# A change to a kernel

A Trainium2 kernel in raw Bass. Each change is traced through the code before it is run; then its result is given, and at the end why.

## The inputs

From the reference program:

~~~python
kernel_name = 'mk_rec_standalone_d1_rec_r8_67ad18'
~~~

The reference program's inputs, by name, type and shape:

~~~text
r_coords: float32 [2048, 10, 2]
r_region_idx: int32 [2048, 10]
r_poi_idx: int32 [2048, 10]
r_car_idx: int32 [2048]
r_week_idx: int32 [2048]
r_time_idx: int32 [2048]
L0_rec_region_tbl: float32 [1250, 8]
L0_rec_poi_tbl: float32 [64, 4]
L0_rec_car_tbl: float32 [62500, 16]
L0_rec_week_tbl: float32 [7, 3]
L0_rec_time_tbl: float32 [1440, 8]
L0_rec_W_rp: float32 [12, 32]
L0_rec_b_rp: float32 [32]
L0_rec_W_co: float32 [2, 8]
L0_rec_b_co: float32 [8]
L0_rec_conv_w: float32 [3, 40, 32]
L0_rec_conv_b: float32 [32]
L0_rec_Wih0: float32 [1024, 59]
L0_rec_Whh0: float32 [1024, 256]
L0_rec_bih0: float32 [1024]
L0_rec_bhh0: float32 [1024]
L0_rec_Wih1: float32 [1024, 256]
L0_rec_Whh1: float32 [1024, 256]
L0_rec_bih1: float32 [1024]
L0_rec_bhh1: float32 [1024]
L0_rec_W1: float32 [256, 512]
L0_rec_b1: float32 [512]
L0_rec_W2: float32 [512, 1024]
L0_rec_b2: float32 [1024]
L0_rec_W3: float32 [1024, 512]
L0_rec_b3: float32 [512]
~~~

## The kernel

This version passes the check below. Parts that the changes do not touch are left out, as marked.

~~~python
from contextlib import ExitStack
import concourse.bass as bass
from concourse import mybir
F32 = mybir.dt.float32
F32R = mybir.dt.float32r
F16 = mybir.dt.float16
BF16 = mybir.dt.bfloat16
I32 = mybir.dt.int32
ALU = mybir.AluOpType
ACT = mybir.ActivationFunctionType
AX = mybir.AxisListType
P = 128
NCOL = 512
GATE_I, GATE_F, GATE_G, GATE_O = range(4)
GATE_ORDER = (GATE_I, GATE_G, GATE_F, GATE_O)
HI, LO = 0, 1
DMA = 16
# ... lines 18 to 22 left out
PAIR = 2
PAIR_WIN = 4
# ... lines 25 to 30 stand in the diff
    def __init__(self, layer, t, counts, bank0, before, slots=None, first=False, last=False, batch=None,
                 x_part=None):
        self.layer, self.t, self.first, self.last = layer, t, first, last
# ... lines 34 to 36 left out
        self.opening = False
        self.follows_opening = False
        self.opens_f = layer == 0 and isinstance(t, int) and t == 1
        self.tile, self.half, self.rec, self.split = counts
        self.bank0 = bank0
        self.before = before
        self.read_slot, self.write_slot = slots if slots else ((t + 1) % 2, t % 2)
        self.gates = [g for g in GATE_ORDER if not (first and g == GATE_F)]
    def place(self, j, g):
        return j * len(self.gates) + self.gates.index(g)
    def bank(self, j, g):
# ... lines 48 to 62 left out
    return Cell(layer, t, base.counts(layer, t), bank0, before, first=(t == 0), last=(layer == 1 and t == last_t),
                batch=base.batch, x_part=x_part)
def opening_cells(steps):
    base = Base(0, steps, plain)
    first = make_cell(base, 0, 0, 0, None, steps - 1)
    first.opening = True
    second = make_cell(base, 0, 1, 6 % 4, (0, base.tile(1)), steps - 1)
    second.x_part = None
    second.follows_opening = True
    return (first, second) + early_cells(base, steps - 1)
def early_cells(base, last_t):
    bank = 14 % 4
# ... lines 75 to 81 left out
    def cell(base, layer, t, bank0, before):
        return "cell", make_cell(base, layer, t, bank0, before, last_t)
# ... lines 84 to 86 left out
        bank = (14 + 6) % 4
# ... lines 88 to 96 left out
            yield "cell", Cell(0, t, (tile + 8, half + 2, rec + 2, half + 2), bank, (1, tile), slots=(odd, even),
                               batch=n, x_part=2)
            yield "cell", Cell(1, None, (tile, half, rec, rec + 2), bank, (0, tile + 16), slots=(even, odd))
# ... lines 100 to 111 left out
        before = (0, base.tiles + tiles)
# ... lines 113 to 133 left out
def build(nc, d):
    B, T, _ = d["r_coords"].shape
    REG, D_REG = d["region_tbl"].shape
    POI, D_POI = d["poi_tbl"].shape
    CAR, D_CAR = d["car_tbl"].shape
    WEEK, D_WEEK = d["week_tbl"].shape
# ... lines 140 to 142 left out
    TAPS, D_NV, D_CONV = d["conv_w"].shape
    D_FEAT = D_REG + D_POI + 2
    D_EMB = D_CAR + D_WEEK + D_TIME
    D_X = D_CONV + D_EMB
    GATES, H = d["Whh0"].shape
    HK = H // P
    M = GATES // P
    D1, D2, D3 = d["W1"].shape[1], d["W2"].shape[1], d["W3"].shape[1]
    K1, K2, O = D1 // P, D2 // P, D3 // P
    STEPS = T - TAPS + 1
    NB = B // NCOL
    GR = NCOL // P
    TT = P // D_CONV
    CH = STEPS // TT
    WIN = (TT + TAPS - 1)
    KF = WIN * D_FEAT
    KP = PAIR_WIN * D_FEAT
    Q = 32
    HALF = NCOL // 2
# ... lines 162 to 167 left out
    with ExitStack() as ctx:
        def sb(name, shape, dt, stack=ctx):
            return stack.enter_context(nc.sbuf_tensor(name, shape, dt))
        def sem(name):
            return ctx.enter_context(nc.semaphore(name))
# ... lines 173 to 182 left out
        feat_t = sb("feat_t", [KF, CH, NCOL], F32)
# ... lines 184 to 189 left out
        emb_in = sb("emb_in", [P, NCOL], F32R)
        wx_rep = sb("wx_rep", [P, M, 7, Q], F32)
        wx = sb("wx", [3 * Q, GATES], F32R)
        we = sb("we", [P, GATES], F32R)
        wh = sb("wh", [P, 3, 2, HK, GATES], F16)
        w_head = sb("w_head", [P, 2, HK, D3], F32R)
# ... lines 196 to 201 left out
        ident = sb("ident", [P, P], F32)
# ... lines 203 to 211 left out
        with ExitStack() as early:
            PAD = (WIN - TAPS) * D_FEAT
            proj_nat = sb("proj_nat", [BIAS_AT + 1, TAPS * D_NV + 1], F32, early)
            proj_t = sb("proj_t", [TAPS * D_NV, PAD + TAPS * D_FEAT + PAD], F32, early)
            proj_bias = sb("proj_bias", [TAPS * D_NV + 1, 1], F32, early)
            conv_w = sb("conv_w", [TAPS * D_NV + 1, TT, D_CONV], F32, early)
# ... lines 218 to 223 stand in the diff
            poi_rest = sb("poi_rest", [P, 2, D_POI], F32, early)
            poi_part = sb("poi_part", [P, 3, D_POI], BF16, early)
            poi_block = sb("poi_block", [P, SIDES, 3, D_POI], BF16, early)
            poi_number = sb("poi_number", [P, 1], F32, early)
# ... lines 228 to 236 left out
        x_in = sb("x_in", [3 * Q, STEPS, NCOL], F32R)
        emb_gates = sb("emb_gates", [P, M, NCOL], F32)
# ... lines 239 to 244 left out
        with ExitStack() as before_layer0:
            w2 = sb("w2", [P, K1, D2], F32, before_layer0)
            w1_nat = sb("w1_nat", [P, HK, D1], F32, before_layer0)
            w1_t = sb("w1_t", [P, K1, H + 1], F32, before_layer0)
# ... lines 249 to 253 left out
        with ExitStack() as before_layer1:
            w_nat.extend(sb(f"w_nat{i}", [P, M, H], F32, before_layer1) for i in (1, 2))
            w12_t = sb("w12_t", [P, K2, H + 1], F32, before_layer1)
        layer_buffers(1)
        with ExitStack() as before_head:
            w3 = sb("w3", [P, K2, D3], F32, before_head)
        h_last = sb("h_last", [P, 2, HK, NCOL], F32R)
        y = sb("y", [P, GR, D3], F32)
        acc = ctx.enter_context(nc.psum_tensor("acc", [P, 4, NCOL], F32))
        aux = ctx.enter_context(nc.psum_tensor("aux", [P, 4, NCOL], F32))
# ... lines 264 to 267 left out
        wx_in = sem("wx_in")
# ... lines 269 to 275 stand in the diff
        zeroed, proj_zeroed, proj_t_zeroed, block_zeroed = (sem("zeroed"), sem("proj_zeroed"), sem("proj_t_zeroed"),
# ... lines 277 to 292 left out
        wh_acc, wh_hi_put, wh_lo_put = sem("wh_acc"), sem("wh_hi_put"), sem("wh_lo_put")
        wx_copied = sem("wx_copied")
        wx_acc, wx_hi_put, wx_lo_put = sem("wx_acc"), sem("wx_hi_put"), sem("wx_lo_put")
        emb_copied = sem("emb_copied")
# ... lines 297 to 303 stand in the diff
        one_ready, head_sum_step, head_bias_acc, head_bias_put = (sem("one_ready"), sem("head_sum_step"),
                                                                  sem("head_bias_acc"), sem("head_bias_put"))
        coords_first_put = sem("coords_first_put")
        first_turned, first_turned_put = sem("first_turned"), sem("first_turned_put")
# ... lines 308 to 314 stand in the diff
        x_put = [sem("x0_put"), sem("x1_put"), sem("x2_put")]
# ... lines 316 to 318 left out
        gate_acc, gate_act = both("gate_acc"), both("gate_act")
        gate_sum = sem("gate_sum")
        ig_done, fc_done, c_done, tanh_c_done = both("ig_done"), both("fc_done"), both("c_done"), both("tanh_c_done")
        h_full_done, h_hi_done, h_done = both("h_full_done"), both("h_hi_done"), both("h_done")
# ... lines 323 to 340 stand in the diff
        def x_count(part, n):
            return ((n * 3 + HALVES_DMAS) * DMA, (n * 3 * (TT - 1) + PAIR * HALVES_DMAS) * DMA,
                    (n + 1) * (3 * TT * DMA))[part]
# ... lines 344 to 352 left out
        def put_x(eng, t, rows, chunk_cols, cols, put):
            for q, part in enumerate((conv_hi, conv_lo, conv_hi)):
                eng.dma_start(x_in[q * Q:(q + 1) * Q, t, cols].bitcast(F32),
                              part[rows, :, :].rearrange("p c n -> p (c n)")[:, chunk_cols].bitcast(F32)
                              ).then_inc(put, DMA)
# ... lines 358 to 365 left out
        def _(sp):
            def load(out, src, loaded):
                sp.dma_start(out, src, allow_slow_non_contiguous=True).then_inc(loaded, DMA)
            def rows_of(k, begin, end):
# ... lines 370 to 382 stand in the diff
                load(proj_nat[row:row + D_REG + D_POI, col:col + D_RP], d["W_rp"], proj_in)
                load(proj_nat[row + D_REG + D_POI:row + D_FEAT, col + D_RP:col + D_NV], d["W_co"], proj_in)
            bias_row = proj_nat[BIAS_AT:BIAS_AT + 1, 0:TAPS * D_NV].rearrange("a (k c) -> a k c", k=TAPS)
            load(bias_row[:, :, 0:D_RP], d["b_rp"].rearrange("(a k c) -> a k c", a=1, k=1)
# ... lines 387 to 433 left out
        def _(pool):
# ... lines 435 to 468 left out
            for n in range(NB):
# ... lines 470 to 523 left out
                else:
                    for c in range(CH):
                        pool.wait_ge(turned[c], n)
                    if n == 1:
                        pool.wait_ge(later_coords_in, DMA)
# ... lines 529 to 533 left out
                    rows = GR * (2 + 2 * WIN)
# ... lines 535 to 542 left out
        def _(act):
            def load(out, src, loaded):
                act.dma_start(out, src, allow_slow_non_contiguous=True).then_inc(loaded, DMA)
# ... lines 546 to 552 stand in the diff
            load(poi_flat[:, :], d["r_poi_idx"][0:NCOL, :].rearrange("b t -> (b t)").rearrange("(r n) -> r n", n=NCOL),
                 poi_flat_in)
            for side in range(SIDES):
                load(poi_tbl[side * POI:(side + 1) * POI, :], d["poi_tbl"], poi_tbl_in)
            def put_proj():
# ... lines 558 to 561 left out
                nc.scalar.copy(proj_bias[:, :], aux[0:TAPS * D_NV + 1, 1, BIAS_AT:BIAS_AT + 1]).then_inc(proj_put, 1)
# ... lines 563 to 568 left out
            def repeat_wx():
                act.wait_ge(wx_scaled, 1)
                for k, first_col, copies, width in ((0, 0, 3, D_CONV), (3, D_CONV, 4, D_EMB)):
                    nc.scalar.copy(wx_rep[:, :, k:k + copies, 0:width],
                                   wx_nat[:, :, first_col:first_col + width].unsqueeze(2)
                                   .to_broadcast([P, M, copies, width])).then_inc(wx_copied, 1)
            def put_w12(m):
                bank = acc[:, (m + 2) % 4, :]
                act.wait_ge(w12_acc, m + 1)
                nc.scalar.copy(w12_t[:, m, :], bank[:, 0:H + 1]).then_inc(w12_put, 1)
# ... lines 579 to 584 left out
            def put_wx_hi():
                for b in range(4):
                    act.wait_ge(wx_acc, b + 1)
                    out, rows = (wx, 3 * Q) if b < 2 else (we, 4 * Q)
                    nc.scalar.copy(out[0:rows, b % 2 * NCOL:(b % 2 + 1) * NCOL], aux[0:rows, WX_BANKS[b], :]
# ... lines 590 to 596 stand in the diff
            def elu_parts(chunk, cols):
                act.wait_ge(conv_acc, chunk + 1)
# ... lines 599 to 604 left out
                nc.scalar.activation(relu_part[:, cols], aux[:, 3, cols], ACT.Relu,
                                     bias=conv_bias[:, 0:1]).then_inc(relu_done, 1)
# ... lines 607 to 609 left out
            def emb_tanhs(n, source):
# ... lines 611 to 614 left out
                nc.scalar.activation(emb_in[:, :], source, ACT.Tanh).then_inc(emb_step, 1)
            def put_emb_gates(n, part):
                for i, (j, g, bank) in enumerate(EMB_PARTS[part]):
                    act.wait_ge(emb_gates_acc, n * M + EMB_BEFORE[part] + i + 1)
                    nc.scalar.copy(emb_gates[:, g * HK + j, :], aux[:, bank, :]).then_inc(emb_gates_put, 1)
            def cell_acts(s):
                layer = s.layer
                for j in range(HK):
                    if layer == 1:
# ... lines 624 to 630 stand in the diff
                            act.wait_ge(gate_acc[layer], count)
                            source = acc[:, s.bank(j, g), :]
                        m = g * HK + j
                        nc.scalar.activation(gates[layer][:, j, g, :], source,
                                             ACT.Tanh if g == GATE_G else ACT.Sigmoid,
                                             bias=gate_bias[:, layer, m:m + 1],
                                             scale=unscale[:, layer, m:m + 1]).then_inc(gate_act[layer], 1)
# ... lines 638 to 643 stand in the diff
                               acc[:, b, :].rearrange("p (k a) -> p k a", k=2)).then_inc(w1_put, 1)
# ... lines 645 to 654 left out
            act.wait_ge(coords_in, DMA)
# ... lines 656 to 659 left out
            put_turned(feat_t[0:KP, 0, :], acc[0:KP, 1, :], first_turned, 1, first_turned_put)
            put_wh_hi(0, 3, 4)
            elu_parts(0, slice(0, HALF))
# ... lines 663 to 678 stand in the diff
            second, *others = others
            cell_acts(second)
# ... lines 681 to 697 left out
        def _(dve):
# ... lines 699 to 703 left out
            nc.vector.memset(one_col[:, :], 1.0).then_inc(one_ready, 1)
# ... lines 705 to 710 stand in the diff
                raw, wrap = idx_raw[k][:, groups, :], idx_wrap[:, groups, :]
                nc.vector.tensor_scalar(wrap, raw, 0.0, float(rows), ALU.is_lt, ALU.mult).then_inc(idx_step, 1)
# ... lines 713 to 717 left out
            def small_indices():
                dve.wait_ge(small_idx_in, 3 * DMA)
# ... lines 720 to 731 left out
            def week_lookup():
                rows = [P, NB * GR, D_WEEK, WEEK]
                dve.wait_ge(small_put, 1)
                dve.wait_ge(week_number_ready, 1)
                nc.vector.tensor_tensor(week_hot[:, :, :], small_idx[:, DAY_AT:DAY_AT + NB * GR].unsqueeze(2)
                                        .to_broadcast([P, NB * GR, WEEK]),
                                        week_number[:, :].unsqueeze(1).to_broadcast([P, NB * GR, WEEK]),
                                        ALU.is_equal).then_inc(week_step, 1)
                dve.wait_ge(week_step, 1)
                dve.wait_ge(week_tbl_in, DMA)
                nc.vector.tensor_tensor(week_part[:, :, :, :], week_hot[:, :, :].unsqueeze(2).to_broadcast(rows),
                                        week_tbl[:, :, :].rearrange("p w d -> p d w").unsqueeze(1).to_broadcast(rows),
                                        ALU.mult).then_inc(week_step, 1)
                dve.wait_ge(week_step, 2)
                nc.vector.tensor_reduce(week_rows[:, :, :], week_part[:, :, :, :], AX.X, ALU.add
                                        ).then_inc(week_put, 1)
            def row_maxima(i):
                dve.wait_ge(w_in[i], DMA)
                nc.vector.tensor_reduce(row_max[:, i, :], w_nat[i][:, :, :], AX.X, ALU.max,
                                        apply_absolute_value=True).then_inc(row_max_done, 1)
# ... lines 752 to 782 left out
            def put_wx_lo():
                for b in range(4):
                    out, rows = (wx, 3 * Q) if b < 2 else (we, 4 * Q)
                    cols = slice(b % 2 * NCOL, (b % 2 + 1) * NCOL)
# ... lines 787 to 798 left out
            def add_biases():
# ... lines 800 to 802 left out
                nc.vector.tensor_copy(b2_col[:, :], aux[:, 3, 4 * M:BIASES]).then_inc(b2_put, 1)
# ... lines 804 to 806 left out
            def add_head_bias():
                dve.wait_ge(w12_put, K2)
                dve.wait_ge(b2_put, 1)
                nc.vector.tensor_tensor(b12[:, :], w12_t[:, :, H], b2_col[:, :], ALU.add).then_inc(b12_ready, 1)
            def sum_head_bias():
                dve.wait_ge(w3_in, DMA)
# ... lines 813 to 815 left out
                for k in range(1, K2):
                    dve.wait_ge(head_sum_step, k)
                    nc.vector.scalar_tensor_tensor(head_sum[:, :], w3[:, k, :], b12[:, k:k + 1], head_sum[:, :],
# ... lines 819 to 825 stand in the diff
                nc.vector.tensor_scalar(poi_wrap[:, :], poi_flat[:, :], 0.0, float(POI), ALU.is_lt, ALU.mult
                                        ).then_inc(poi_step, 1)
                dve.wait_ge(poi_step, 1)
                nc.vector.tensor_tensor(poi_wrap[:, :], poi_wrap[:, :], poi_flat[:, :], ALU.add).then_inc(poi_step, 1)
# ... lines 830 to 839 stand in the diff
            def poi_parts():
                dve.wait_ge(poi_tbl_in, SIDES * DMA)
                rest = poi_tbl
                for k in range(3):
                    nc.vector.tensor_copy(poi_part[:, k, :], rest[:, :] if k == 0 else poi_rest[:, k - 1, :]
                                          ).then_inc(poi_part_put, 1)
                    if k < 2:
                        dve.wait_ge(poi_part_put, k + 1)
                        nc.vector.tensor_tensor(poi_rest[:, k, :], rest[:, :] if k == 0 else poi_rest[:, k - 1, :],
                                                poi_part[:, k, :], ALU.subtract).then_inc(poi_part_step, 1)
                        dve.wait_ge(poi_part_step, k + 1)
                dve.wait_ge(block_zeroed, 1)
                dve.wait_ge(poi_part_put, 3)
                for side in range(SIDES):
                    rows = slice(side * POI, (side + 1) * POI)
                    nc.vector.tensor_copy(poi_block[rows, side, :, :], poi_part[rows, :, :]).then_inc(poi_block_put, 1)
            def put_poi():
                dve.wait_ge(poi_acc, 1)
                rows = aux[:, 2, 0:GR * T * 3 * D_POI].rearrange("p (r s q f) -> p r s q f", s=SIDES, q=3, f=D_POI)
                nc.vector.tensor_copy(poi_sum[:, :, :, :], rows[:, :, :, 2, :]).then_inc(poi_sum_step, 1)
# ... lines 860 to 905 left out
            def update_c(s, layer, j):
                tile = s.tile + j * len(s.gates)
                c = cell_c[layer][:, j, :]
                i_gate, f_gate, g_gate = (gates[layer][:, j, g, :] for g in (GATE_I, GATE_F, GATE_G))
                if layer == 0 and not s.first:
                    if s.opens_f:
                        dve.wait_ge(emb_gates_put, (s.batch + 1) * M)
                    for g in s.gates[0:-1]:
                        add_embeddings(s, j, g)
                dve.wait_ge(gate_act[layer], tile + 2)
                if s.first:
                    nc.vector.tensor_tensor(c, i_gate, g_gate, ALU.mult).then_inc(c_done[layer], 1)
                else:
                    nc.vector.tensor_tensor(ig[:, j, :], i_gate, g_gate, ALU.mult).then_inc(ig_done[layer], 1)
                if not s.first:
                    if layer == 0:
                        add_embeddings(s, j, GATE_O)
                    dve.wait_ge(gate_act[layer], tile + 3)
                    nc.vector.tensor_tensor(c, f_gate, c, ALU.mult).then_inc(fc_done[layer], 1)
                    dve.wait_ge(ig_done[layer], s.rec + (j + 1))
                    dve.wait_ge(fc_done[layer], s.rec + (j + 1))
                    nc.vector.tensor_tensor(c, c, ig[:, j, :], ALU.add).then_inc(c_done[layer], 1)
            def update_h(s, layer, j):
                split = s.split + j
                o_gate, th = gates[layer][:, j, GATE_O, :], tanh_c[layer][:, j, :]
                dve.wait_ge(gate_act[layer], s.tile + (j + 1) * len(s.gates))
                dve.wait_ge(tanh_c_done[layer], s.half + (j + 1))
                if s.last:
                    last = s.batch * HK + j
                    nc.vector.tensor_tensor(h_full[:, j, :], o_gate, th, ALU.mult).then_inc(last_step, 1)
                    dve.wait_ge(last_step, last * 2 + 1)
                    nc.vector.tensor_copy(h_last[:, HI, j, :], h_full[:, j, :]).then_inc(last_step, 1)
                    dve.wait_ge(last_step, last * 2 + 2)
                    nc.vector.tensor_tensor(h_last[:, LO, j, :], h_full[:, j, :], h_last[:, HI, j, :].bitcast(F32),
                                            ALU.subtract).then_inc(h_done[layer], 1)
                    return
                hi = h_part[layer][:, s.write_slot, HI, j, :]
                lo = h_part[layer][:, s.write_slot, LO, j, :]
                nc.vector.tensor_tensor(h_full[:, j, :], o_gate, th, ALU.mult).then_inc(h_full_done[layer], 1)
                nc.vector.tensor_tensor(hi, o_gate, th, ALU.mult).then_inc(h_hi_done[layer], 1)
# ... lines 946 to 951 stand in the diff
                    sums(s, 0)
                    if s.left is not None:
                        update_h(s.left, 1, 1)
                    update_c(s, layer, 0)
                    sums(s, 1)
                    update_c(s, layer, 1)
                    update_h(s, layer, 0)
                    update_h(s, layer, 1)
                elif layer == 0:
                    update_c(s, layer, 0)
                    update_c(s, layer, 1)
                    update_h(s, layer, 0)
                    update_h(s, layer, 1)
                else:
                    update_c(s, layer, 0)
                    update_h(s, layer, 0)
                    update_c(s, layer, 1)
                    if not s.leaves:
                        update_h(s, layer, 1)
# ... lines 971 to 985 stand in the diff
            row_scales(1)
# ... lines 987 to 1007 stand in the diff
            later = slice(GR, NB * GR)
            indices(1, "region", REG, later, (later_idx_in, 2 * DMA))
            cell(third)
# ... lines 1011 to 1016 left out
            dve.wait_ge(b3_in, DMA)
# ... lines 1018 to 1036 left out
                        nc.vector.tensor_tensor(y[:, g, :], aux[:, g, :], b_head[:, :], ALU.add
                                                ).then_inc(y_put, 1)
# ... lines 1039 to 1045 stand in the diff
                    mm = nc.tensor.matmul(acc[:, (m + 2) % 4, 0:H + 1], w2[:, k, m * P:(m + 1) * P], w1_t[:, k, :],
                                          start=(k == 0), stop=(k == K1 - 1))
                mm.then_inc(w12_acc, 1)
            def turn_wh(i, free, begin=0):
                for a, ready in enumerate(free, begin):
                    k, q = QUARTERS[a]
                    if a < 2:
                        pe.wait_ge(w_scaled[i], (a + 1) * (M // 2))
                    pe.wait_ge(*ready)
                    for b in range(4):
                        m = 4 * q + b
                        mm = nc.tensor.transpose(aux[:, WH_BANKS[i][a], b * P:(b + 1) * P],
                                                 w_nat[i][:, m, k * P:(k + 1) * P], ident[:, :])
                    mm.then_inc(wh_acc, 1)
            def turn_wx(free):
                pe.wait_ge(wx_copied, 3)
                for b in range(4):
                    first_copy, copies = (0, 3) if b < 2 else (3, 4)
                    pe.wait_ge(*free[b])
                    for i in range(4):
                        m = b % 2 * 4 + i
                        mm = nc.tensor.transpose(aux[0:copies * Q, WX_BANKS[b], i * P:(i + 1) * P],
# ... lines 1068 to 1074 left out
            def turn_proj():
                rows, cols = BIAS_AT + 1, TAPS * D_NV + 1
# ... lines 1077 to 1083 left out
            def band():
                pe.wait_ge(proj_put, 2)
                pe.wait_ge(conv_w_in, 2 * DMA)
                for s in range(TT):
                    at = PAD - s * D_FEAT
                    mm = nc.tensor.matmul(aux[0:KF, 0, s * D_CONV:(s + 1) * D_CONV], proj_t[:, at:at + KF],
# ... lines 1090 to 1093 left out
            def spread_poi(begin, end):
                pe.wait_ge(poi_spread_ready, 1)
                pe.wait_ge(poi_row_put, 1)
                for i in range(begin, end):
                    if i == 3:
                        pe.wait_ge(small_put, 1)
                    elif i == 4:
                        pe.wait_ge(poi_hot_put, 1)
                    nc.tensor.matmul(spread_bank(i), poi_spread[:, i, :], poi_row[:, :], start=True, stop=True
                                     ).then_inc(poi_spread_acc, 1)
            def poi_rows():
                pe.wait_ge(poi_block_put, SIDES)
                pe.wait_ge(poi_hot_put, POI_PIECES)
                width = SIDES * 3 * D_POI
                for g in range(GR // SIDES):
                    for t in range(T):
                        at = (g * T + t) * width
                        mm = nc.tensor.matmul(aux[:, 2, at:at + width], poi_hot[:, g * P:(g + 1) * P, t],
                                              poi_block[:, :, :, :].rearrange("k s q f -> k (s q f)"),
                                              start=True, stop=True)
# ... lines 1114 to 1122 stand in the diff
            def sum_head_bias():
                pe.wait_ge(one_ready, 1)
                pe.wait_ge(head_sum_step, K2)
                nc.tensor.matmul(aux[:, 0, :], one_col[:, 0:1].to_broadcast([P, P]), head_sum[:, :], start=True,
                                 stop=True).then_inc(head_bias_acc, 1)
            def turn_steps(out, begin, steps, done):
                for g in range(GR):
                    mm = nc.tensor.transpose(out[0:steps * D_FEAT, g * P:(g + 1) * P],
                                             feat[:, g, begin:begin + steps, :].rearrange("p t f -> p (t f)"),
                                             ident[:, :])
                mm.then_inc(done, 1)
            def turn_emb(out):
                for g in range(GR):
                    mm = nc.tensor.transpose(out[:, g * P:(g + 1) * P],
                                             emb[:, g, :, :].rearrange("p q f -> p (q f)"), ident[:, :])
                mm.then_inc(emb_turned, 1)
            def conv_pair(s):
                for half in range(2):
                    mm = nc.tensor.matmul(aux[half * 2 * D_CONV:(half + 1) * 2 * D_CONV, 3, 0:HALF],
                                          conv_band[0:KP, 0:2 * D_CONV], feat_t[0:KP, s, half * HALF:(half + 1) * HALF],
                                          start=True, stop=True)
                mm.then_inc(conv_acc, 1)
            def emb_product(n, part):
                for j, g, bank in EMB_PARTS[part]:
# ... lines 1147 to 1152 stand in the diff
                if s.follows_opening:
                    pe.wait_ge(x_second_put, HALVES_DMAS * DMA)
                if s.x_part is not None:
                    pe.wait_ge(x_put[s.x_part], x_count(s.x_part, s.batch))
                for j in range(HK):
                    for g in s.gates:
                        m = g * HK + j
                        rows = slice(m * P, (m + 1) * P)
# ... lines 1161 to 1176 stand in the diff
                                    pe.wait_ge(h_done[0], s.half + (c + 1))
                                for a, b in ((HI, HI), (HI, LO), (LO, HI)):
                                    mm = nc.tensor.matmul(bank, wh[:, 1, a, c, rows],
# ... lines 1180 to 1182 left out
                        if not s.first:
                            for c in range(HK):
                                if opens:
                                    pe.wait_ge(h_done[layer], s.half + (c - 1 + (ahead if layer == 1 else 0)))
                                for a, b in ((HI, HI), (HI, LO), (LO, HI)):
                                    mm = nc.tensor.matmul(bank, wh[:, own_w, a, c, rows],
                                                          h_part[layer][:, s.read_slot, b, c, :],
                                                          start=False, stop=(c == HK - 1 and a == LO))
                        mm.then_inc(gate_acc[layer], 1)
# ... lines 1192 to 1197 stand in the diff
                    mm = nc.tensor.transpose(acc[:, k // 2, (k % 2 * HK + a) * P:(k % 2 * HK + a + 1) * P],
# ... lines 1199 to 1213 stand in the diff
            turn_proj()
            poi_rows()
            for m in range(6, K2):
# ... lines 1217 to 1221 left out
            for even_odd in range(2):
                pe.wait_ge(rows_first_in[even_odd], 2 * GR * DMA)
            pe.wait_ge(poi_put, SIDES)
            pe.wait_ge(coords_first_put, 1)
            pe.wait_ge(w12_put, K2)
            turn_steps(acc[:, 1, :], 0, PAIR_WIN, first_turned)
            turn_wh(0, [(wh_lo_put, 1)], begin=3)
            pe.wait_ge(first_turned_put, 1)
# ... lines 1230 to 1262 stand in the diff
            pe.wait_ge(wh_lo_put, 12)
            cell(fifth)
            sum_head_bias()
            for stage in stages(pe, NB, STEPS):
# ... lines 1267 to 1277 left out
                elif kind == "emb_gates":
                    n, part = stage[1:]
                    if part == 0:
                        pe.wait_ge(emb_ready, (n + 1) * 2)
                        pe.wait_ge(turned_put[0], n + 1)
                    else:
                        pe.wait_ge(emb_gates_put, n * M + EMB_BEFORE[part])
# ... lines 1285 to 1321 left out
~~~

## The check

Each version is built for the chip and then run in the instruction-level simulator with its race detector on. The run must end, and the outputs must be finite and agree with the reference within bounds. A version can fail by a data race, a semaphore race, a deadlock, NaN or inf, wrong values, a read of memory that it has not written, or a refusal by the build. The simulator fills memory that was never written with NaN and refuses most reads of bytes that still belong to an earlier tile.

## Change 1, to the kernel above

~~~diff
--- before.py
+++ after.py
@@ -25,6 +25,7 @@
 SIDES = 2
 POI_PIECES = 5
 WARM_UP = 8
+W2_PARTS = 4
 CAR_AT, TIME_AT, DAY_AT, SMALL = 0, 32, 64, 96
 BIAS_AT = 64
 class Cell:
@@ -218,6 +219,7 @@
             small_raw = sb("small_raw", [SMALL, P], I32, early)
             small_wrap = sb("small_wrap", [SMALL, P], F32, early)
             small_rows = sb("small_rows", [SMALL, 2], F32, early)
+            b1_nat = sb("b1_nat", [K1, P], F32, early)
             bias_nat = sb("bias_nat", [BIASES, P], F32, early)
             poi_sum = sb("poi_sum", [P, GR // SIDES * T, SIDES, D_POI], F32, early)
             poi_tbl = sb("poi_tbl", [P, D_POI], F32, early)
@@ -269,7 +271,8 @@
         bias_loaded, bias_turned = sem("bias_loaded"), sem("bias_turned")
         proj_in, conv_w_in = sem("proj_in"), sem("conv_w_in")
         week_tbl_in, b1_in = sem("week_tbl_in"), sem("b1_in")
-        w1_in, w2_in, w3_in, b3_in = sem("w1_in"), [sem("w2_in0"), sem("w2_in1")], sem("w3_in"), sem("b3_in")
+        w1_in, w2_in, w3_in, b3_in = (sem("w1_in"), [sem(f"w2_in{i}") for i in range(W2_PARTS)], sem("w3_in"),
+                                       sem("b3_in"))
         rows_first_in = [sem("rows_even_in"), sem("rows_odd_in")]
         rows_in = [sem("rows0_in"), sem("rows1_in")]
         emb_rows_in = sem("emb_rows_in")
@@ -297,7 +300,7 @@
         proj_turned, proj_put = sem("proj_turned"), sem("proj_put")
         band_acc, band_put = sem("band_acc"), sem("band_put")
         conv_bias_acc, conv_bias_put = sem("conv_bias_acc"), sem("conv_bias_put")
-        w1_turned, w1_put = sem("w1_turned"), sem("w1_put")
+        w1_turned, w1_put, b1_turned = sem("w1_turned"), sem("w1_put"), sem("b1_turned")
         w12_acc, w12_put = sem("w12_acc"), sem("w12_put")
         head_acc, head_hi_put, head_low_put = sem("head_acc"), sem("head_hi_put"), sem("head_low_put")
         b12_ready = sem("b12_ready")
@@ -308,7 +311,7 @@
         turned, turned_put = [sem("turned0"), sem("turned1")], [sem("turned0_put"), sem("turned1_put")]
         emb_turned, emb_act, emb_step, emb_ready = sem("emb_turned"), sem("emb_act"), sem("emb_step"), sem("emb_ready")
         emb_gates_acc, emb_gates_put = sem("emb_gates_acc"), sem("emb_gates_put")
-        emb_gates_odd_put = sem("emb_gates_odd_put")
+        emb_gates_f_put = sem("emb_gates_f_put")
         conv_acc = sem("conv_acc")
         relu_done, neg_done, tanh_done = sem("relu_done"), sem("neg_done"), sem("tanh_done")
         elu_step, conv_hi_put, conv_lo_put = sem("elu_step"), sem("conv_hi_put"), sem("conv_lo_put")
@@ -323,18 +326,20 @@
         last_step = sem("last_step")
         y_acc, y_put, y_free, y_out = sem("y_acc"), sem("y_put"), sem("y_free"), sem("y_out")
         ahead = 2
+        OPENING_TILES = 6
         OWN_STEPS = (WIN, T - WIN)
         tables = {"region": d["region_tbl"], "poi": d["poi_tbl"], "car": d["car_tbl"], "time": d["time_tbl"]}
         EMB_PARTS = [[(j, g, i) for i, g in enumerate((GATE_I, GATE_G, GATE_O))] for j in range(HK)]
         EMB_PARTS.append([(j, GATE_F, 2 * j) for j in range(HK)])
         EMB_BEFORE = (0, 3, 6)
-        EMB_FIRST = [(j, g, i % 4) for i, (j, g, _) in enumerate(sum(EMB_PARTS, []))]
+        EMB_FIRST = [(j, g, (0, 2, 3)[i % 3]) for i, (j, g, _) in enumerate(sum(EMB_PARTS, []))]
+        EMB_BY_DVE = EMB_BEFORE[-1]
         QUARTERS = [(k, q) for k in range(HK) for q in range(2)]
         WX_BANKS = (0, 1, 3, 2)
         SPREAD_BANKS = (0, 1, 3, 2, 0)
-        WH_BANKS = ((0, 1, 2, 0), (2, 0, 1, 3), (2, 0, 1, 3))
+        WH_BANKS = ((0, 1, 2, 0), (2, 0, 3, 2), (2, 0, 1, 3))
         acc_read = (gate_sum, gate_act[1])
-        head_bank = (acc[:, 2, :], aux[:, 1, :])
+        head_bank = aux[:, 1, :]
         def spread_bank(i):
             return aux[:, SPREAD_BANKS[i], :]
         HALVES_DMAS = 3 * 2
@@ -370,13 +375,15 @@
                 return d[k].rearrange("(g p) t -> p g t", p=P)[:, begin:end, :]
             load(w1_nat[:, :, :], d["W1"].rearrange("(a p) n -> p a n", p=P), w1_in)
             w2_rows = d["W2"].rearrange("(k p) n -> p k n", p=P)
-            def load_w2(half):
-                cols = slice(half * (D2 // 2), (half + 1) * (D2 // 2))
-                load(w2[:, :, cols], w2_rows[:, :, cols], w2_in[half])
+            def load_w2(part):
+                cols = slice(part * (D2 // W2_PARTS), (part + 1) * (D2 // W2_PARTS))
+                load(w2[:, :, cols], w2_rows[:, :, cols], w2_in[part])
             load_w2(0)
+            load_w2(1)
             load(w_nat[0][:, :, :], d["Whh0"].rearrange("(m p) k -> p m k", p=P), w_in[0])
             load(wx_nat[:, :, 0:D_X], d["Wih0"].rearrange("(m p) k -> p m k", p=P), wx_in)
-            load_w2(1)
+            load_w2(2)
+            load_w2(3)
             sp.wait_ge(proj_zeroed, 2)
             for k in range(TAPS):
                 row, col = k * D_FEAT, k * D_NV
@@ -546,7 +553,7 @@
             nc.scalar.preload_act_table(ACT.Sigmoid)
             load(idx_raw["region"][:, 0:GR, :], d["r_region_idx"].rearrange("(g p) t -> p g t", p=P)[:, 0:GR, :],
                  first_idx_in)
-            load(w1_t[:, :, H], d["b1"].rearrange("(k p) -> p k", p=P), b1_in)
+            load(b1_nat[:, :], d["b1"].rearrange("(k p) -> k p", p=P), b1_in)
             act.wait_ge(small_zeroed, 1)
             for k, at in (("car", CAR_AT), ("time", TIME_AT), ("week", DAY_AT)):
                 load(small_raw[at:at + NB * GR, :], d[f"r_{k}_idx"].rearrange("(g p) -> g p", p=P), small_idx_in)
@@ -590,7 +597,7 @@
                                    ).then_inc(wx_hi_put, 1)
             def put_head_hi(a):
                 act.wait_ge(head_acc, a + 1)
-                nc.scalar.copy(w_head[:, HI, a, :], head_bank[a]).then_inc(head_hi_put, 1)
+                nc.scalar.copy(w_head[:, HI, a, :], head_bank).then_inc(head_hi_put, 1)
             def put_turned(out, source, ready, count, put):
                 act.wait_ge(ready, count)
                 nc.scalar.copy(out, source).then_inc(put, 1)
@@ -624,7 +631,7 @@
                         act.wait_ge(h_done[1], ahead + s.half + j - 1)
                     for g in s.gates:
                         count = s.tile + s.place(j, g) + 1
-                        if layer == 0:
+                        if layer == 0 and not s.opening:
                             act.wait_ge(gate_sum, count)
                             source = gates[0][:, j, g, :]
                         else:
@@ -638,6 +645,8 @@
                     act.wait_ge(c_done[layer], s.half + j + 1)
                     nc.scalar.activation(tanh_c[layer][:, j, :], cell_c[layer][:, j, :], ACT.Tanh
                                          ).then_inc(tanh_c_done[layer], 1)
+            act.wait_ge(b1_turned, 1)
+            nc.scalar.copy(w1_t[:, :, H], aux[:, 3, 0:K1]).then_inc(w1_put, 1)
             for b in range(2):
                 act.wait_ge(w1_turned, b + 1)
                 nc.scalar.copy(w1_t[:, 2 * b:2 * b + 2, 0:H],
@@ -663,16 +672,15 @@
             scale_rows(1)
             put_wh_hi(1)
             emb_tanhs(0, acc[:, 0, :])
-            for i in range(0, M, 2):
-                if i == 4:
-                    put_head_hi(0)
-                j, g, bank = EMB_FIRST[i]
-                act.wait_ge(emb_gates_acc, i + 1)
-                nc.scalar.copy(emb_gates[:, g * HK + j, :], aux[:, bank, :]).then_inc(emb_gates_put, 2)
+            put_head_hi(0)
             act.wait_ge(bias_ready, 1)
             first, *others = opening_cells(STEPS)
             cell_acts(first)
-            put_turned(feat_t[0:KP, 1, :], aux[0:KP, 2, :], turned[0], 1, turned_put[0])
+            put_turned(feat_t[0:KP, 1, :], acc[0:KP, 3, :], turned[0], 1, turned_put[0])
+            for i in range(EMB_BY_DVE, M):
+                j, g, bank = EMB_FIRST[i]
+                act.wait_ge(emb_gates_acc, i + 1)
+                nc.scalar.copy(emb_gates[:, g * HK + j, :], aux[:, bank, :]).then_inc(emb_gates_f_put, 1)
             put_head_hi(1)
             elu_parts(1, slice(0, HALF))
             scale_rows(2)
@@ -705,6 +713,7 @@
             for at, rows in ((CAR_AT, CAR), (TIME_AT, TIME), (DAY_AT, WEEK)):
                 nc.vector.memset(small_rows[at:at + Q, 0:1], float(rows)).then_inc(small_step, 1)
                 nc.vector.memset(small_rows[at:at + Q, 1:2], float(rows - 1)).then_inc(small_step, 1)
+            dve.sem_inc(gate_sum, OPENING_TILES)
             dve.sem_inc(y_free, 1)
             def indices(i, k, rows, groups, loaded):
                 dve.wait_ge(*loaded)
@@ -819,7 +828,7 @@
                                                    ALU.mult, ALU.add).then_inc(head_sum_step, 1)
             def put_head_lo(a):
                 dve.wait_ge(head_hi_put, a + 1)
-                nc.vector.tensor_tensor(w_head[:, LO, a, :], head_bank[a], w_head[:, HI, a, :].bitcast(F32),
+                nc.vector.tensor_tensor(w_head[:, LO, a, :], head_bank, w_head[:, HI, a, :].bitcast(F32),
                                         ALU.subtract).then_inc(head_low_put, 1)
             def poi_indices():
                 dve.wait_ge(poi_flat_in, DMA)
@@ -830,10 +839,10 @@
                 dve.wait_ge(poi_step, 2)
                 nc.vector.tensor_scalar(poi_row[:, :], poi_wrap[:, :], 0.0, float(POI - 1), ALU.max, ALU.min
                                         ).then_inc(poi_row_put, 1)
-            def poi_one_hot():
+            def poi_one_hot(begin, end):
                 dve.wait_ge(number_ready, SIDES)
                 columns = poi_hot[:, :, :].rearrange("p b t -> p (b t)")
-                for i in range(POI_PIECES):
+                for i in range(begin, end):
                     dve.wait_ge(poi_spread_acc, i + 1)
                     nc.vector.tensor_scalar(columns[:, i * NCOL:(i + 1) * NCOL], spread_bank(i), poi_number[:, 0:1], None,
                                             ALU.is_equal).then_inc(poi_hot_put, 1)
@@ -946,6 +955,12 @@
                 dve.wait_ge(h_full_done[layer], split + 1)
                 dve.wait_ge(h_hi_done[layer], split + 1)
                 nc.vector.tensor_tensor(lo, h_full[:, j, :], hi, ALU.subtract).then_inc(h_done[layer], 1)
+            def copy_emb_gates(begin, end):
+                for i in range(begin, end):
+                    j, g, bank = EMB_FIRST[i]
+                    dve.wait_ge(emb_gates_acc, i + 1)
+                    nc.vector.tensor_copy(emb_gates[:, g * HK + j, :], aux[:, bank, :]
+                                          ).then_inc(emb_gates_put, 1 if i + 1 < EMB_BY_DVE else M - i)
             def cell(s):
                 layer = s.layer
                 if s.first and layer == 0:
@@ -971,15 +986,15 @@
             indices(0, "region", REG, slice(0, GR), (first_idx_in, DMA))
             small_indices()
             poi_indices()
-            poi_parts()
             row_maxima(0)
             row_scales(0)
             put_small()
             scale_wx()
-            poi_one_hot()
-            week_lookup()
+            poi_one_hot(0, 3)
+            poi_parts()
+            poi_one_hot(3, POI_PIECES)
+            row_maxima(1)
             put_poi()
-            row_maxima(1)
             row_maxima(2)
             put_band()
             put_conv_bias()
@@ -987,21 +1002,23 @@
             add_biases()
             put_wx_lo()
             put_wh_lo(0)
+            week_lookup()
             elu(0, slice(0, HALF), (0, slice(0, HALF)), ())
             put_wh_lo(1)
             split_emb(0)
-            for i in range(1, M, 2):
-                if i == 5:
-                    put_head_lo(0)
-                j, g, bank = EMB_FIRST[i]
-                dve.wait_ge(emb_gates_acc, i + 1)
-                nc.vector.tensor_copy(emb_gates[:, g * HK + j, :], aux[:, bank, :]).then_inc(emb_gates_odd_put, 1)
+            put_head_lo(0)
             first, second, third, fourth, fifth = opening_cells(STEPS)
-            dve.wait_ge(emb_gates_odd_put, M // 2)
-            cell(first)
+            update_c(first, 0, 0)
+            copy_emb_gates(0, 2)
+            update_c(first, 0, 1)
+            copy_emb_gates(2, 4)
+            update_h(first, 0, 0)
+            copy_emb_gates(4, EMB_BY_DVE)
+            update_h(first, 0, 1)
             add_head_bias()
             put_head_lo(1)
             elu(1, slice(0, HALF), (0, slice(HALF, NCOL)), ())
+            dve.wait_ge(emb_gates_f_put, M - EMB_BY_DVE)
             cell(second)
             put_wh_lo(2)
             dve.wait_ge(x_second_put, HALVES_DMAS * DMA)
@@ -1039,7 +1056,7 @@
         @block.tensor
         def _(pe):
             def product_w12(m):
-                pe.wait_ge(w2_in[m // 4], DMA)
+                pe.wait_ge(w2_in[m * W2_PARTS // K2], DMA)
                 if m >= 4:
                     pe.wait_ge(w12_put, m - 3)
                 for k in range(K1):
@@ -1114,9 +1131,11 @@
                 mm.then_inc(poi_acc, 1)
             def product_head(a, begin=0, end=K2):
                 pe.wait_ge(w3_in, DMA)
-                pe.wait_ge(w12_put, K2) if a == 0 else pe.wait_ge(emb_gates_odd_put, 3)
+                if begin == 0:
+                    pe.wait_ge(wh_lo_put, 2) if a == 0 else pe.wait_ge(head_low_put, 1)
+                pe.wait_ge(w12_put, K2)
                 for k in range(begin, end):
-                    mm = nc.tensor.matmul(head_bank[a], w12_t[:, k, a * P:(a + 1) * P], w3[:, k, :],
+                    mm = nc.tensor.matmul(head_bank, w12_t[:, k, a * P:(a + 1) * P], w3[:, k, :],
                                           start=(k == 0), stop=(k == K2 - 1))
                 if end == K2:
                     mm.then_inc(head_acc, 1)
@@ -1147,6 +1166,13 @@
                     m = g * HK + j
                     nc.tensor.matmul(aux[:, bank, :], we[:, m * P:(m + 1) * P], emb_in[:, :],
                                      start=True, stop=True).then_inc(emb_gates_acc, 1)
+            def emb_products_first(begin, end):
+                for i in range(begin, end):
+                    j, g, bank = EMB_FIRST[i]
+                    pe.wait_ge(*((wh_lo_put, (6, 8, 7)[i]) if i < 3 else (emb_gates_put, i - 2)))
+                    m = g * HK + j
+                    nc.tensor.matmul(aux[:, bank, :], we[:, m * P:(m + 1) * P], emb_in[:, :],
+                                     start=True, stop=True).then_inc(emb_gates_acc, 1)
             def cell(s):
                 layer = s.layer
                 own_w = 2 * layer
@@ -1161,16 +1187,21 @@
                         bank = acc[:, s.bank(j, g), :]
                         place = s.place(j, g)
                         opens = place == 0
-                        if place >= 4:
+                        if s.opening:
+                            if place >= 4:
+                                pe.wait_ge(gate_act[0], place - 3)
+                        elif s.follows_opening and place < 4:
+                            pe.wait_ge(gate_act[0], place + 3)
+                        elif place >= 4:
                             pe.wait_ge(acc_read[layer], s.tile + (place - 3))
-                        elif s.opening:
-                            if place == HK:
-                                pe.wait_ge(head_low_put, 1)
                         else:
                             before_layer, before_end = s.before
                             pe.wait_ge(acc_read[before_layer], before_end + (place - 3))
                         if layer == 0:
-                            mm = nc.tensor.matmul(bank, wx[:, rows], x_in[:, s.t, :], start=True, stop=s.first)
+                            mm = nc.tensor.matmul(bank, wx[:, rows], x_in[:, s.t, :], start=True,
+                                                  stop=s.first and not s.opening)
+                            if s.opening:
+                                mm = nc.tensor.matmul(bank, we[:, rows], emb_in[:, :], start=False, stop=True)
                         else:
                             for c in range(HK):
                                 if opens:
@@ -1192,6 +1223,8 @@
             pe.wait_ge(ident_ready, 1)
             for _ in range(WARM_UP):
                 nc.tensor.matmul(aux[:, 2, 0:P], ident[:, :], ident[:, :], start=True, stop=True)
+            pe.wait_ge(b1_in, DMA)
+            nc.tensor.transpose(aux[:, 3, 0:K1], b1_nat[:, :], ident[0:K1, 0:K1]).then_inc(b1_turned, 1)
             pe.wait_ge(w1_in, DMA)
             for k in range(K1):
                 for a in range(HK):
@@ -1199,15 +1232,14 @@
                                              w1_nat[:, a, k * P:(k + 1) * P], ident[:, :])
                 if k % 2 == 1:
                     mm.then_inc(w1_turned, 1)
-            pe.wait_ge(w1_put, 2)
-            pe.wait_ge(b1_in, DMA)
+            pe.wait_ge(w1_put, 3)
             product_w12(0)
             turn_small()
             product_w12(1)
-            spread_poi(0, 4)
+            spread_poi(0, 3)
             product_w12(2)
             product_w12(3)
-            spread_poi(4, POI_PIECES)
+            spread_poi(3, POI_PIECES)
             product_w12(4)
             product_w12(5)
             pe.wait_ge(poi_hot_put, POI_PIECES)
@@ -1230,33 +1262,26 @@
             pe.wait_ge(wx_lo_put, 3)
             conv_pair(0)
             product_head(0, 0, K2 // 2)
-            turn_wh(1, [(wh_lo_put, 3), (wh_lo_put, 4), (wh_lo_put, 2), (relu_done, 1)])
+            turn_wh(1, [(wh_lo_put, 3), (wh_lo_put, 4), (relu_done, 1), (wh_lo_put, 5)])
             pe.wait_ge(emb_copied, 1)
             turn_emb(acc[:, 0, :])
             product_head(0, K2 // 2, K2)
+            first, second, *others = opening_cells(STEPS)
             pe.wait_ge(emb_ready, 2)
-            for i, (j, g, bank) in enumerate(EMB_FIRST):
-                if i < 4:
-                    pe.wait_ge(wh_lo_put, (6, 7, 5, 8)[i])
-                elif i % 2 == 0:
-                    pe.wait_ge(emb_gates_put, i - 2)
-                else:
-                    pe.wait_ge(emb_gates_odd_put, (i - 3) // 2)
-                m = g * HK + j
-                nc.tensor.matmul(aux[:, bank, :], we[:, m * P:(m + 1) * P], emb_in[:, :],
-                                 start=True, stop=True).then_inc(emb_gates_acc, 1)
-            first, second, *others = opening_cells(STEPS)
             cell(first)
-            product_head(1, 0, K2 // 2)
+            emb_products_first(0, 3)
+            product_head(1, 0, 2)
+            emb_products_first(3, 6)
+            product_head(1, 2, 4)
             pe.wait_ge(rows_in[0], rows_count(0, 0))
-            pe.wait_ge(emb_gates_put, M)
-            turn_steps(aux[:, 2, :], PAIR, PAIR_WIN, turned[0])
-            product_head(1, K2 // 2, K2)
+            pe.wait_ge(gate_act[0], 4)
+            turn_steps(acc[:, 3, :], PAIR, PAIR_WIN, turned[0])
+            emb_products_first(6, M)
+            product_head(1, 4, K2)
             pe.wait_ge(turned_put[0], 1)
-            pe.wait_ge(emb_gates_odd_put, M // 2)
             conv_pair(1)
             cell(second)
-            turn_wh(2, [(emb_gates_put, M), (emb_gates_put, 6), (head_low_put, HK), (relu_done, 2)])
+            turn_wh(2, [(emb_gates_put, 5), (emb_gates_f_put, 1), (head_low_put, HK), (relu_done, 2)])
             third, fourth, fifth = others
             cell(third)
             cell(fourth)
~~~

### Trace

1. Hunks in order.
   - W2_PARTS = 4.
   - New SBUF tensor b1_nat [K1, P].
   - w2_in becomes four semaphores; b1_turned is new.
   - emb_gates_odd_put becomes emb_gates_f_put.
   - OPENING_TILES, EMB_FIRST banks (0,2,3), EMB_BY_DVE = 6, WH_BANKS[1] = (2,0,3,2), head_bank = aux bank 1.
   - W2 loads in four parts; b1 loaded by rows.
   - ACT: one head bank, opening cell read from acc, b1 column copy on w1_put, feat_t source acc bank 3, F gate copies.
   - DVE: sem_inc(gate_sum, 6), poi_one_hot split, reordering, copy_emb_gates between update_c/update_h of the first cell, wait on emb_gates_f_put.
   - PE: product_w12 wait, product_head waits, emb_products_first, opening cell with an added `we` product, b1 transpose, spread split, new waits in turn_wh(1), turn_wh(2) and around conv_pair(1).

2. b1 path. The ACT queue loads b1_nat, PE waits `b1_in, DMA`, and the transpose writes aux[:, 3, 0:K1]. The w1 turn uses banks k // 2 with two ACT copies, so K1 = 4. Input [4,128] with ident[0:4,0:4] gives [128,4], fp32 throughout. ACT copies to w1_t[:, :, H] and increments w1_put; two further copies make 3, and PE waits 3. Warm-up wrote bank 2. The next printed write of bank 3 is spread 2, after that wait. Closed.

3. W2. product_w12(m) waits w2_in[m*4//8]: m=0,1 use part 0, m=2,3 part 1, m=7 part 3. turn_wh and product_w12(6..) show K2 = 8 (`w12_put, m - 3` with banks mod 4), and each part covers D2/4 columns, two blocks. Closed.

4. spread_poi(0,3) uses banks 0,1,3; piece 3 (bank 2) waits small_put and piece 4 (bank 0) waits poi_hot_put 1. DVE runs pieces 0-2, poi_parts, then 3-4. poi_parts waits only on loads, zeroing and its own counts. No cycle. week_lookup moved later, still ahead of split_emb(0).

5. gate_sum starts at 6 through DVE. The opening cell has tiles 0..5 and does not use it. Second cell: tile = 6, ACT counts begin at 7, and PE place 4 waits 6+1 = 7. Third cell: before_end = 14, as before. DVE itself issues the later increments. Does 6 early release anyone? No printed wait has a value from 1 to 6: the opening and follows_opening branches use gate_act. Closed.

6. acc banks. First cell, bank0 = 0: places 0..5 in banks 0,1,2,3,0,1; places 4,5 wait gate_act 1,2. Bank 0 was read by emb_tanhs, covered by emb_ready 2. turn_steps writes acc bank 3 after gate_act 4 (place 3). Second cell, bank0 = 2: places 0..3 in banks 2,3,0,1 wait 3,4,5,6, matching first places 2,3,4,5. Bank 3's feature copy is covered by turned_put[0] 1. The x product has stop false and the `we` product start=False, stop=True in the same bank, so the sum is complete before gate_acc. Values match the earlier separate sum.

7. Head bank. product_head(0) begins on wh_lo_put 2, the quarter that used bank 1; wx bank 1 was released by wx_lo_put 2. WH_BANKS[1] avoids bank 1. product_head(1,0,2) waits head_low_put 1, which follows both readers of the first product. The intermediate matmuls go to other banks, and the Trainium skill's PSUM page limits a first_mm clear to its own bank, so the split sums survive.

8. turn_wh(1): banks 2,0,3,2 wait wh_lo_put 3 (quarter 2), 4 (quarter 3), relu_done 1 (conv_pair(0), bank 3), wh_lo_put 5 (its own first quarter). DVE reaches put_wh_lo(1) after elu(0), which needs conv_acc 1 already issued. No cycle.

9. emb_products_first banks: i=0..7 are 0,2,3,0,2,3,0,2. i<3 wait wh_lo_put 6, 8, 7: last users of banks 0, 2, 3. i=3,4,5 wait emb_gates_put 1,2,3; i=6 waits 4 (copy 3, bank 0); i=7 waits 5 (copy 4, bank 2). DVE increments 1 for i=0..4 and M - 5 = 3 for i=5: 1,2,3,4,5,8. Total 8 agrees with the n*M waits later. ACT copies 6 and 7 give emb_gates_f_put 2, awaited before cell(second) on DVE.

10. turn_wh(2), first quarter, bank 2: its wait is emb_gates_put 5, but product 7 sits in bank 2 and ACT reads it. Is that read unprotected? PE runs cell(second) first; place 4 waits gate_sum 7, which DVE can give only after `dve.wait_ge(emb_gates_f_put, M - EMB_BY_DVE)`. That wait orders both F copies. Closed.

11. conv_pair(1) writes aux bank 3, columns 0:HALF. The last earlier user of bank 3 is product i=5, read by DVE's `nc.vector.tensor_copy(emb_gates..., aux[:, bank, :])` in copy_emb_gates(4, 6). Which PE wait follows that copy? PE's waits after issuing product 5:
    - product_head(1,2,4): w3_in, w12_put.
    - rows_in[0]; gate_act[0] 4.
    - products 6 and 7: emb_gates_put 4 and 5. Copy 4 brings the count to 5; copy 5 would bring it to 8.
    - product_head(1,4,K2): begin is not 0, so w3_in and w12_put only.
    - turned_put[0] 1.
    conv_pair contains no wait.

12. Does turned_put[0] carry the order indirectly? ACT increments it after cell_acts(first), whose latest DVE dependence is c_done[0] 2, from update_c(first, 0, 1). DVE issues that before copy_emb_gates(2, 4) and (4, 6). ACT's emb copies come after put_turned and wait only emb_gates_acc. gate_act depends on gate_acc and bias_ready. No path leads from copy 5 to conv_pair(1). The removed line `pe.wait_ge(emb_gates_odd_put, M // 2)` used to supply it.

13. The order then rests on duration alone: copy 5 follows copy 4 directly on DVE, while PE has product 7 and four head matmuls between. Data may come out right, but the matmul write and the DVE read of bank 3 are unordered, and the Trainium skill's PSUM page asks for a semaphore guard by bank and quadrant.

14. Deadlock scan: DVE copy 0 needs product 0, issued after cell(first), which needs only gate_act 1,2; product 3 needs copy 0; head_low_put 1 comes before update_c. update_h(first,0,0) needs tanh_c 1 from ACT. Everything advances.

15. Weighing: counts, banks and values agree elsewhere. The sole fault found is PE's conv_pair(1) write to aux bank 3 against DVE's read of product 5, absent on every path of waits, so a detector that follows semaphores should report it. The forecast is a data race.

Verdict before the run: it fails with a data race (chance of passing: 8 in 100).

### Result

The version failed with a data race.

~~~text
PsumBankConflict: PSUM bank conflict (core 0): PE WRITE(aux) and the earlier DVE READ(aux) both use PSUM bank 7, partitions 0-31, and nothing orders them: the earlier instruction is DVE instruction #91 and engine PE is only synchronized with DVE instructions through #90.
Prior Instruction I-2739 : DVE TensorCopy out=[dt.float32@emb_gates_set+3584:[[4096, 128], [1, 512]]] in=[dt.float32@aux_set+1536:[[2048, 128], [1, 512]]]  update:S[emb_gates_put]+=3
Current Instruction I-4574 :  PE Matmult wait:S[turned0_put]>=1 out=[dt.float32@aux_set+1536:[[2048, 64], [1, 256]]] in=[dt.float32@feat_t_set+512:[[1024, 56], [1, 256]], dt.float32@conv_band_set:[[128, 56], [1, 64]]] start_tensor_calc=True stop_tensor_calc=True tile_size=(64, 64) tile_position=(0, 0) 
~~~

## Trying a fix

Step 11 found it: PSUM bank 7 is aux bank 3. The DVE read adding 3 to `emb_gates_put` is copy 5; the PE write is `conv_pair(1)`, which carries only the `turned0_put` wait. The repair makes PE wait for count 5 + 3 = `M`.

~~~diff
--- before.py
+++ after.py
@@ -1280,4 +1280,5 @@
             product_head(1, 4, K2)
             pe.wait_ge(turned_put[0], 1)
+            pe.wait_ge(emb_gates_put, M)
             conv_pair(1)
             cell(second)
~~~

Only copy 5 brings `emb_gates_put` to 8, so the wait puts its read before `conv_pair(1)`. No cycle arises: product 5 is already issued, and `update_h(first, 0, 0)` needs only the first cell's activations. Bank 2 in `turn_wh(2)` stays ordered through `gate_sum` 7, as step 10 shows. The remaining risk is a later fault in left-out lines that this early stop hid; the traced counts make passing likely. Chance of passing: 88 in 100.

The patched version passed the check.

The run confirms that the added `pe.wait_ge(emb_gates_put, M)` cures the race in the simulator; the patched version was not run on a chip. It gives up only the overlap of `conv_pair(1)` and later PE work with copy 5, and puts back, at a later place, the line `pe.wait_ge(emb_gates_put, M)` that the change deleted; the rest of the change stays. The forecast's `gate_sum` 7 order for bank 2 rests on the left-out `add_embeddings` for its increments.

## Why change 1 failed

TensorE may write a quadrant of a PSUM bank again only when waits, one alone or a chain of them, order the write after another engine's last read there. This follows from the Trainium skill's PSUM page, which asks for a semaphore guard by bank and quadrant. Before the change, `pe.wait_ge(emb_gates_put, M)` and `pe.wait_ge(emb_gates_odd_put, M // 2)` put PE after all the copies.

A chip is exposed too (not run): by that page, a TensorE write and a VectorE read overlapping in one bank and quadrant raise `PSUM_COLLISION` and return wrong data. An early write would also overwrite columns 0 to `HALF` - 1 of the product.

The trace in hindsight. The forecast was right. Step 11 decided it by listing PE's waits after product 5; step 12 ruled out an indirect order through `turned_put[0]`.

Step 3 takes K2 = 8 from lines that do not fix it; the old `w2_in[m // 4]` with two halves supports the value. Steps 5 and 10 rest partly on the left-out `add_embeddings` for the later `gate_sum` increments. Step 14 says that `cell(first)` needs only `gate_act` 1 and 2; PE's `cell` also waits on `x_put` where `x_part` is not None, and the lines that set `x_part` for the first cell are left out.

The patched version keeps the early `gate_sum` increment, the opening cell's added product, the shared head bank and the `turn_wh` waits, and its run passed, so the simulator found no second fault there. The trace named none.

To carry over. When a change moves PSUM copies to another engine and deletes a wait for all of them, take each later write to those banks and check that some wait, direct or through a chain of waits, orders it after the last copy of that bank. Here 5 covered DVE's copies out of bank 2 but left the last read of bank 3 open.
